# A change to a kernel

A Trainium2 kernel in raw Bass for eight cores. Each change is traced through the code before it is run; then its result is given, and at the end why.

## The reference

~~~python
import numpy as np
import jax
import jax.numpy as jnp
def _softmax(x, axis=-1):
    return jax.nn.softmax(x, axis=axis)
def _gelu(x):
    return jax.nn.gelu(x, approximate=True)
def _silu(x):
    return jax.nn.silu(x)
def _sigmoid(x):
    return jax.nn.sigmoid(x)
def _layernorm(x, axis=-1, eps=1e-5):
    m = jnp.mean(x, axis=axis, keepdims=True)
    v = jnp.var(x, axis=axis, keepdims=True)
    return (x - m) / jnp.sqrt(v + eps)
def _scatter_add(tgt, idx, src, axis=0):
    return tgt.at[idx].add(src)
def _segment_sum(src, seg, n):
    return jax.ops.segment_sum(src, seg, n)
kernel_name = 'mk_prb_d1_jaxref_1024_9348d3'
def setup_inputs(seed: int = 0):
    np.random.seed(seed)
    _w = jnp.asarray
    def _L0_attn_setup():
        import jax, jax.numpy as jnp
        import numpy as np
        import math
        D_MODEL, N_HEADS, D_K, D_C, D_HR = (1024, 8, 128, 32, 32)
        B, S = (4, 2048)
        key = jax.random.key(seed)
        ks = jax.random.split(key, 17)
        def lin(k, fan_in, fan_out):
            lim = 1.0 / math.sqrt(fan_in)
            kw, kb = jax.random.split(k)
            W = jax.random.uniform(kw, (fan_in, fan_out), jnp.float32, -lim, lim)
            b = jax.random.uniform(kb, (fan_out,), jnp.float32, -lim, lim)
            return (W, b)
        W_DQ, b_DQ = lin(ks[0], D_MODEL, D_C)
        W_UQ, b_UQ = lin(ks[1], D_C, N_HEADS * D_K)
        W_DKV, b_DKV = lin(ks[2], D_MODEL, D_C)
        W_UK, b_UK = lin(ks[3], D_C, N_HEADS * D_K)
        W_UV, b_UV = lin(ks[4], D_C, N_HEADS * D_K)
        W_QR, b_QR = lin(ks[5], D_C, N_HEADS * D_HR)
        W_KR, b_KR = lin(ks[6], D_MODEL, D_HR)
        W_O, b_O = lin(ks[7], N_HEADS * D_K, D_MODEL)
        h_t = jax.random.normal(ks[8], (B, S, D_MODEL), jnp.float32)
        return {'h_t': h_t, 'W_DQ': W_DQ, 'b_DQ': b_DQ, 'W_UQ': W_UQ, 'b_UQ': b_UQ, 'W_DKV': W_DKV, 'b_DKV': b_DKV, 'W_UK': W_UK, 'b_UK': b_UK, 'W_UV': W_UV, 'b_UV': b_UV, 'W_QR': W_QR, 'b_QR': b_QR, 'W_KR': W_KR, 'b_KR': b_KR, 'W_O': W_O, 'b_O': b_O}
    _L0_attn_in = _L0_attn_setup()
    def _L0_ffn_setup():
        import jax, jax.numpy as jnp
        import numpy as np
        B, T, D, E, FF, K = (4, 1024, 1024, 8, 2048, 2)
        SINKHORN_ITERS = 3
        def _sinkhorn(log_alpha, iters=SINKHORN_ITERS):
            for _ in range(iters):
                log_alpha = log_alpha - jax.nn.logsumexp(log_alpha, axis=-1, keepdims=True)
                log_alpha = log_alpha - jax.nn.logsumexp(log_alpha, axis=-2, keepdims=True)
            gates = jnp.exp(log_alpha)
            return gates / (jnp.sum(gates, axis=-1, keepdims=True) + 1e-08)
        key = jax.random.key(seed)
        ks = jax.random.split(key, 7)
        scale = 0.02
        return {'x': jax.random.normal(ks[0], (B, T, D), dtype=jnp.float32), 'router_w': jax.random.normal(ks[1], (E, D), dtype=jnp.float32) * scale, 'router_b': jnp.zeros((E,), dtype=jnp.float32), 'temperature': jnp.ones((1,), dtype=jnp.float32) * 0.5, 'wg': jax.random.normal(ks[2], (E, D, FF), dtype=jnp.float32) * scale, 'wp': jax.random.normal(ks[3], (E, D, FF), dtype=jnp.float32) * scale, 'wo': jax.random.normal(ks[4], (E, FF, D), dtype=jnp.float32) * scale}
    _L0_ffn_in = _L0_ffn_setup()
    _d = {
        "L0_attn_h_t": _L0_attn_in["h_t"],
        "L0_attn_W_DQ": _L0_attn_in["W_DQ"],
        "L0_attn_b_DQ": _L0_attn_in["b_DQ"],
        "L0_attn_W_UQ": _L0_attn_in["W_UQ"],
        "L0_attn_b_UQ": _L0_attn_in["b_UQ"],
        "L0_attn_W_DKV": _L0_attn_in["W_DKV"],
        "L0_attn_b_DKV": _L0_attn_in["b_DKV"],
        "L0_attn_W_UK": _L0_attn_in["W_UK"],
        "L0_attn_b_UK": _L0_attn_in["b_UK"],
        "L0_attn_W_UV": _L0_attn_in["W_UV"],
        "L0_attn_b_UV": _L0_attn_in["b_UV"],
        "L0_attn_W_QR": _L0_attn_in["W_QR"],
        "L0_attn_b_QR": _L0_attn_in["b_QR"],
        "L0_attn_W_KR": _L0_attn_in["W_KR"],
        "L0_attn_b_KR": _L0_attn_in["b_KR"],
        "L0_attn_W_O": _L0_attn_in["W_O"],
        "L0_attn_b_O": _L0_attn_in["b_O"],
        "L0_ffn_router_w": _L0_ffn_in["router_w"],
        "L0_ffn_router_b": _L0_ffn_in["router_b"],
        "L0_ffn_temperature": _L0_ffn_in["temperature"],
        "L0_ffn_wg": _L0_ffn_in["wg"],
        "L0_ffn_wp": _L0_ffn_in["wp"],
        "L0_ffn_wo": _L0_ffn_in["wo"],
    }
    _x0 = _d["L0_attn_h_t"]
    _d["L0_attn_h_t"] = jax.random.normal(jax.random.fold_in(jax.random.key(seed), 1), (8, 2048, 1024), dtype=_x0.dtype)
    del _x0
    return _d
def reference(L0_attn_h_t, L0_attn_W_DQ, L0_attn_b_DQ, L0_attn_W_UQ, L0_attn_b_UQ, L0_attn_W_DKV, L0_attn_b_DKV, L0_attn_W_UK, L0_attn_b_UK, L0_attn_W_UV, L0_attn_b_UV, L0_attn_W_QR, L0_attn_b_QR, L0_attn_W_KR, L0_attn_b_KR, L0_attn_W_O, L0_attn_b_O, L0_ffn_router_w, L0_ffn_router_b, L0_ffn_temperature, L0_ffn_wg, L0_ffn_wp, L0_ffn_wo):
    def _L0_attn_ref(h_t, W_DQ, b_DQ, W_UQ, b_UQ, W_DKV, b_DKV, W_UK, b_UK, W_UV, b_UV, W_QR, b_QR, W_KR, b_KR, W_O, b_O):
        import jax, jax.numpy as jnp
        import numpy as np
        import math
        D_MODEL, N_HEADS, D_K, D_C, D_HR = (1024, 8, 128, 32, 32)
        B, S = (4, 2048)
        b, s, _ = h_t.shape
        c_q = h_t @ W_DQ + b_DQ
        c_kv = h_t @ W_DKV + b_DKV
        q_c = (c_q @ W_UQ + b_UQ).reshape(b, s, N_HEADS, D_K).transpose(0, 2, 1, 3)
        k_c = (c_kv @ W_UK + b_UK).reshape(b, s, N_HEADS, D_K).transpose(0, 2, 1, 3)
        v_c = (c_kv @ W_UV + b_UV).reshape(b, s, N_HEADS, D_K).transpose(0, 2, 1, 3)
        q_r = (c_q @ W_QR + b_QR).reshape(b, s, N_HEADS, D_HR).transpose(0, 2, 1, 3)
        k_r = (h_t @ W_KR + b_KR)[:, None, :, :]
        k_r = jnp.broadcast_to(k_r, (b, N_HEADS, s, D_HR))
        q = jnp.concatenate([q_c, q_r], axis=-1)
        k = jnp.concatenate([k_c, k_r], axis=-1)
        scale = 1.0 / math.sqrt(D_K + D_HR)
        scores = jnp.einsum('bhsd,bhtd->bhst', q, k) * scale
        attn = jax.nn.softmax(scores, axis=-1)
        o = jnp.einsum('bhst,bhtd->bhsd', attn, v_c)
        o = o.transpose(0, 2, 1, 3).reshape(b, s, N_HEADS * D_K)
        return o @ W_O + b_O
    def _L0_ffn_ref(x, router_w, router_b, temperature, wg, wp, wo):
        import jax, jax.numpy as jnp
        import numpy as np
        B, T, D, E, FF, K = (4, 1024, 1024, 8, 2048, 2)
        SINKHORN_ITERS = 3
        def _sinkhorn(log_alpha, iters=SINKHORN_ITERS):
            for _ in range(iters):
                log_alpha = log_alpha - jax.nn.logsumexp(log_alpha, axis=-1, keepdims=True)
                log_alpha = log_alpha - jax.nn.logsumexp(log_alpha, axis=-2, keepdims=True)
            gates = jnp.exp(log_alpha)
            return gates / (jnp.sum(gates, axis=-1, keepdims=True) + 1e-08)
        temp = jnp.maximum(temperature, 0.1)
        scores = (jnp.einsum('btd,ed->bte', x, router_w) + router_b) / temp
        gates = _sinkhorn(scores)
        topk_vals, topk_idx = jax.lax.top_k(gates, K)
        topk_gates = topk_vals / (jnp.sum(topk_vals, axis=-1, keepdims=True) + 1e-08)
        g = jax.nn.relu(jnp.einsum('btd,edf->btef', x, wg))
        p = jnp.einsum('btd,edf->btef', x, wp)
        all_out = jnp.einsum('btef,efd->bted', g * p, wo)
        gathered = jnp.take_along_axis(all_out, topk_idx[..., None], axis=2)
        expert_out = jnp.sum(gathered * topk_gates[..., None], axis=2)
        return x + expert_out
    x = L0_attn_h_t
    xn = _layernorm(x, axis=-1)
    x = x + _L0_attn_ref(xn, L0_attn_W_DQ, L0_attn_b_DQ, L0_attn_W_UQ, L0_attn_b_UQ, L0_attn_W_DKV, L0_attn_b_DKV, L0_attn_W_UK, L0_attn_b_UK, L0_attn_W_UV, L0_attn_b_UV, L0_attn_W_QR, L0_attn_b_QR, L0_attn_W_KR, L0_attn_b_KR, L0_attn_W_O, L0_attn_b_O) + _L0_ffn_ref(xn, L0_ffn_router_w, L0_ffn_router_b, L0_ffn_temperature, L0_ffn_wg, L0_ffn_wp, L0_ffn_wo)
    return x
~~~

## The kernel

This version passes the check below. Parts that the changes do not touch are left out, as marked.

~~~python
import math
import contextlib
import numpy as np
import ml_dtypes
import concourse.bass as bass
import concourse.mybir as mybir
F32 = mybir.dt.float32
BF16 = mybir.dt.bfloat16
F16 = mybir.dt.float16
I32 = mybir.dt.int32
AF = mybir.ActivationFunctionType
ALU = mybir.AluOpType
AX = mybir.AxisListType
D = 1024
# ... lines 15 to 18 left out
E = 8
FF = 2048
EPS = 1e-5
SC = 1.0 / math.sqrt(DK + DHR)
# ... lines 23 to 36 stand in the diff
             + ["t_pre", "t_tr", "t_pj", "t_tm", "t_q", "t_s", "t_pv", "t_uz", "t_gt", "t_wp",
# ... lines 38 to 44 stand in the diff
GPOS = {"A1": 0, "A2": 1, "P1": 2, "P2": 3, "A3": 4, "P3": 5, "A4": 6}
GLEN = 7
A5POS = 3 * GLEN
RKPOS = A5POS + 10
LSPOS = RKPOS + 6
def gate_steps(n):
    out = []
    if n < 3 * GLEN:
        for nm, o in GPOS.items():
            if n % GLEN == o:
                out.append((nm, n // GLEN))
    if n == A5POS:
        out.append(("A5", 0))
    if n == RKPOS:
        out.append(("RK", 0))
    if n == LSPOS:
        out.append(("LS", 0))
# ... lines 62 to 64 left out
    nv = len([x for x in V_TILES if x <= i])
    return nv, i + 1 - nv
UNIT_OF = {_e: _e + 1 for _e in range(7)}
# ... lines 68 to 73 stand in the diff
    if e not in UNIT_OF:
        return []
    return list(range(K1 if e == 0 else 0, 16))
def next_unit(e):
    return UNIT_OF.get(e + 1)
def projected(e, ft):
    if e % 2 == 0 or ft not in YFT:
        return []
    i = 4 * (e // 2) + 2 * YFT.index(ft)
    return [i, i + 1]
def plan():
    where, before, last, order = {}, {}, {}, [0, 1, 2, 3]
    def use(u, allowed):
        k = [x for x in order if x in allowed][0]
        order.remove(k)
        order.append(k)
# ... lines 90 to 108 left out
        for ft in range(16):
# ... lines 110 to 127 left out
def freed(use):
# ... lines 129 to 151 left out
    if k == "G":
        return "s_relu", 16 * i + use[2] + 1
    if k == "P":
        return "v_h", 16 * i + use[2] + 1
    if JORD[use[2]] == 4:
        return "v_er", 2 * i + 1
    return "v_ea", 5 * i + use[2] + 1
def build_nc(T):
    NT = T // 128
    NB = T // 512
    WHERE, BEFORE = plan()
    nc = bass.Bass("TRN2", target_bir_lowering=False)
    dx = nc.dram_tensor("x", [T, D], F32, kind="ExternalInput").ap()
    dy = nc.dram_tensor("y", [T, D], F32, kind="ExternalOutput").ap()
    dw = {}
    for nm, shp in [("wo_attn", [H * DK, D]), ("wg", [E, D, FF]), ("wp", [E, D, FF]), ("wexp", [E, FF, D]),
# ... lines 168 to 177 stand in the diff
        for nm, shp, dt in [
            ("cb", [128, 512], BF16), ("cf", [128, KW], F32), ("tok", [128, NT, 1], F32), ("io", [128, 5], F16), ("rb16", [128, 2 * NT], F16),
            ("wcat", [128, 8, 104], BF16),
            ("rbB", [128, 8], F32), ("tmpB", [128, 4], F32), ("epsc", [128, 1], F32),
            ("P96", [128, T], BF16), ("kk2", [128, T], BF16), ("ckt", [128, NT, 32], BF16),
            ("Gt", [128, 8, 64], BF16), ("gcst", [128, 8], BF16), ("wpr", [128, 2, D], BF16), ("c0", [1, D], BF16),
            ("qt", [128, 2, 2, 512], BF16), ("Eb", [128, 4, 1024], BF16),
            ("ucp", [128, 512], F32), ("zcp", [128, 512], F32), ("rz", [128, 512], F32),
# ... lines 186 to 193 stand in the diff
            ("rl", [128, 2, CAP], BF16),
        ]:
            S[nm] = en(nc.sbuf_tensor("s_" + nm, shp, dt)).ap()
        pb = en(nc.psum_tensor("psum8", [128, 4096], F32)).ap()
        pbf = pb.bitcast(BF16)
        m = {s: en(nc.semaphore("sem_" + s)) for s in SEM_NAMES}
# ... lines 200 to 202 left out
        for q, nm in enumerate(("eyeb", "onesb", "ltri")):
# ... lines 204 to 206 left out
        S["ec"] = S["cf"][:, KE:KE + 24].rearrange("p (k e) -> p k e", k=3)
        S["bcat"] = S["cf"][0:96, KB:KB + 1]
# ... lines 209 to 217 stand in the diff
        xbk = [S["xT"][:, :, 0:512], S["Eb"].rearrange("p a b -> p (a b)")[:, 0:4096].rearrange(
            "p (c t) -> p c t", c=8)]
        pre = S["yg"].rearrange("p a b -> p (a b)").bitcast(BF16)
# ... lines 221 to 224 left out
        lav = S["la"].rearrange("p (i e) -> p i e", e=8)
        gexv = S["gex"].rearrange("p (i e) -> p i e", e=8)
# ... lines 227 to 230 left out
        oh1 = S["oh"][:, 0, :].rearrange("p (i e) -> p i e", e=8)
        oh2 = S["oh"][:, 1, :].rearrange("p (i e) -> p i e", e=8)
        obh = S["yg"].rearrange("p a b -> p (a b)").bitcast(F16)[:, 0:4096].rearrange("p (b j) -> p b j", j=32)
# ... lines 234 to 238 left out
        gk = S["gk"].rearrange("p (i e) -> p i e", e=8)
# ... lines 240 to 258 left out
        def _(q):
# ... lines 260 to 263 left out
            q.dma_start(out=S["cb"], in_=dw["pb"]).then_inc(m["qc"], 16)
            q.dma_start(out=S["cf"], in_=dw["pk"][:, 0:KW]).then_inc(m["qc2"], 16)
            q.dma_start(out=wst, in_=dw["pk"][:, KW:KF].rearrange("p (k w) -> p k w", k=3)).then_inc(m["qc2"], 16)
            for i in range(2, XSLOTS):
                load_x(i)
# ... lines 269 to 280 stand in the diff
                    i = 4 * b + k
                    q.dma_start(out=yg[k], in_=dy[i * 128:(i + 1) * 128, :]).then_inc(m["al%d" % k], 16)
                for k in range(4):
                    i = 4 * b + k
                    q.wait_ge(m["v_y"], i + 1)
                    q.dma_start(out=dy[i * 128:(i + 1) * 128, :], in_=yg[k]).then_inc(m["as"], 16)
            q.wait_ge(m["yi"], 16 * NT)
            q.wait_ge(m["as"], 16 * NT)
            q.wait_ge(m["sc"], 80 * E)
            q.wait_ge(m["v_fl"], 1)
            bad = q.value_load(S["fl"][0:1, 1:2])
            with q.If(bad > 0):
                q.wait_ge(m["r_sl"], 8)
                q.dma_start(out=dxs2.rearrange("(j p) d -> p j d", p=128),
                            in_=rzr.unsqueeze(1).broadcast_to([128, E * REG // 128, D])).then_inc(m["r_z"], 16)
# ... lines 296 to 300 left out
                for b in range(E * 4):
# ... lines 302 to 305 left out
                    for j in range(4):
                        n = 4 * b + j
                        q.wait_ge(m["r_so"], n + 1)
                        q.dma_start(out=dor2[n * 128:(n + 1) * 128, :], in_=S["yg"][:, 0, :]).then_inc(m["r_st"], 16)
                for i in range(NT):
# ... lines 311 to 314 left out
                    q.dma_start(out=dy[i * 128:(i + 1) * 128, :], in_=rgx[:, 0, :]).then_inc(m["r_y"], 16)
                q.wait_ge(m["r_y"], 16 * NT)
        @block.gpsimd
        def _(g):
            g.memset(warm, 0.0).then_inc(m["p_wm"], 1)
            g.dma_start(out=pre[0:33, 0:4096], in_=dw["pw"]).then_inc(m["qk"], 16)
            g.dma_start(out=S["c0"], in_=dw["bo"].rearrange("(o d) -> o d", o=1)).then_inc(m["qk"], 16)
            g.dma_start(out=S["Gt"][64:97, :, 32:64], in_=dw["pq"].rearrange("p (h c) -> p h c", h=8)).then_inc(m["qk"], 16)
            def load_w(e, i):
                w = NW * e + i
                dst = ring[:, w % NW, :]
                if i < 8:
                    hf, gp, ch = i // 4, (i % 4) // 2, i % 2
                    if e >= 1:
                        g.wait_ge(m["t_p" if gp else "t_g"], 16 * (e - 1) + 8 * hf + 8)
                    src = dw["wp" if gp else "wg"][e, :, hf * 1024:(hf + 1) * 1024]
                    g.dma_start(out=dst.rearrange("p (c f) -> p c f", c=4),
                                in_=src.rearrange("(p c) f -> p c f", c=8)[:, 4 * ch:4 * ch + 4, :]).then_inc(m["w%d" % i], 16)
                else:
                    k = i - 8
                    if e >= 1:
                        if k < 3:
                            g.wait_ge(m["t_wf"], 3 * (e - 1) + k + 1)
                        else:
                            g.wait_ge(m["t_o"], 5 * e)
# ... lines 340 to 370 stand in the diff
                        g.wait_ge(m["yg%d" % j], 16 * (e + 1))
                g.wait_ge(m["v_ea"], 5 * e + q + 1)
                j = JORD[q]
                r = 128 if j < 4 else 32
                off = bass.IndirectOffsetOnAxis(ap=S["lsts"][0:r, 5 * e + j:5 * e + j + 1], axis=0)
                g.indirect_dma_start(out=dy, out_offset=off, in_=yg[j][0:r, :], in_offset=None,
                                     bounds_check=T - 1, oob_is_err=False).then_inc(m["sc"], 16)
            for i in range(NT):
                g.wait_ge(m["s_xn"], i + 1)
                g.tensor_scalar(xin[:, i % XSLOTS, :], xin[:, i % XSLOTS, :], S["rsd"][:, i, 1:2], S["nmr"][:, i:i + 1],
                                ALU.mult, ALU.add).then_inc(m["p_r"], 1)
                if i == 0:
                    g.wait_ge(m["qc"], 16)
                    g.tensor_copy(iobj, iob.unsqueeze(2).broadcast_to([128, 128, 32])).then_inc(m["p_mv"], 1)
# ... lines 385 to 391 left out
            load_w(0, 3)
            g.wait_ge(m["w2"], 16)
            g.wait_ge(m["yi"], 16 * NT)
            load_w(0, 4)
            load_w(0, 5)
            g.wait_ge(m["t_pj"], NB)
            g.wait_ge(m["v_tk"], 1)
            g.wait_ge(m["v_t"], 18)
            g.tensor_tensor(oev.rearrange("p (k i) e -> p k i e", k=2),
                            S["oh"].rearrange("p k (i e) -> p k i e", e=8),
                            S["tok"].unsqueeze(1).broadcast_to([128, 2, NT, 8]), ALU.mult).then_inc(m["p_mv"], 1)
            g.wait_ge(m["p_mv"], 2)
            g.wait_ge(m["v_g"], 40)
            g.tensor_tensor(obv[:, 0:NT, :].rearrange("p j (e a) -> p j e a", a=5),
# ... lines 406 to 431 stand in the diff
                if e + 1 < E:
                    for i in range(8, NW):
                        load_w(e + 1, i)
            g.wait_ge(m["v_fl"], 1)
            bad = g.value_load(S["fl"][0:1, 1:2])
            with g.If(bad > 0):
                g.wait_ge(m["r_z"], 16)
                for i in range(NT):
                    g.wait_ge(m["r_xn"], i + 1)
                    for k in range(2):
                        g.indirect_dma_start(out=dxs2, out_offset=bass.IndirectOffsetOnAxis(ap=rsl[:, k, i:i + 1], axis=0),
                                             in_=rxn, in_offset=None).then_inc(m["r_sc"], 16)
                for b in range(E * 4):
# ... lines 445 to 458 left out
                g.wait_ge(m["r_st"], 16 * E * 16)
                for i in range(NT):
                    if i >= 1:
                        g.wait_ge(m["r_vy"], i)
                    for k in range(2):
                        g.indirect_dma_start(out=rgg[:, k, :], out_offset=None, in_=dor2,
                                             in_offset=bass.IndirectOffsetOnAxis(ap=rsl[:, k, i:i + 1], axis=0)
                                             ).then_inc(m["r_g"], 16)
                    g.wait_ge(m["r_x"], 16 * (NT + i + 1))
                    g.tensor_scalar(rgx[:, 0, :], rgx[:, 0, :], S["rsd"][:, i, 1:2], S["nmr"][:, i:i + 1],
                                    ALU.mult, ALU.add).then_inc(m["r_pr"], 1)
        @block.tensor
        def _(t):
# ... lines 472 to 685 left out
            def up(e, ft, i, nm, sem):
                k = take((nm, e, ft))
                for c in range(8):
# ... lines 689 to 691 left out
                    wt = ring[:, wi, :].rearrange("p (c f) -> p c f", c=4)
# ... lines 693 to 696 left out
            def down(e, q):
                k = take(("O", e, q))
                j = JORD[q]
                for f in range(16):
# ... lines 701 to 704 left out
                    wt = ring[:, 8 + f // 4, :].rearrange("p (f d) -> p f d", f=4)
# ... lines 706 to 712 left out
            def down_rest(e, q):
                k = take(("O", e, q))
                for f4 in range(4):
                    wt = ring[:, 8 + f4, :].rearrange("p (f d) -> p f d", f=4)
# ... lines 717 to 761 left out
            with t.If(bad > 0):
                for b in range(E * 4):
# ... lines 764 to 771 left out
                    for ft in range(16):
# ... lines 773 to 777 left out
                        for i, sem in ((0, "r_tg"), (1, "r_tp")):
                            wt = rwc[:, i, :].rearrange("p (c f) -> p c f", c=8)
# ... lines 780 to 785 left out
                    for j in range(4):
# ... lines 787 to 789 left out
                        for f in range(16):
                            wt = rwc[:, 2 + f // 4, :].rearrange("p (f d) -> p f d", f=4)
# ... lines 792 to 834 left out
        def _(v):
# ... lines 836 to 961 left out
                done(v.tensor_tensor(S["selb"].rearrange("p (i e) -> p i e", e=8), oh1, oh2, ALU.add))
# ... lines 963 to 975 left out
            def ranks_of(k):
                o = k * 1024
                v.wait_ge(m["t_gt"], 10)
                rk = pb[:, o:o + 128].rearrange("p (i e) -> p i e", e=8)
                v.tensor_tensor(gexv, oh1, rk, ALU.mult).then_inc(m["v_g"], 1)
                v.tensor_tensor(lav, oh2, rk, ALU.mult).then_inc(m["v_g"], 1)
                v.tensor_copy(S["rk"], pb[:, o:o + 128]).then_inc(m["v_t"], 1)
                v.reduce_max(gs[0:1, 0, 7:8], pb[0:1, o + 512:o + 520], axis=AX.X).then_inc(m["v_t"], 1)
                r, a = S["rab"][:, 0], S["rab"][:, 1]
                v.wait_ge(m["v_g"], 32)
                v.reduce_sum(r[:, 0, :].unsqueeze(2), gexv, axis=AX.X).then_inc(m["v_g"], 1)
                v.reduce_sum(r[:, 1, :].unsqueeze(2), lav, axis=AX.X).then_inc(m["v_g"], 1)
                v.wait_ge(m["v_t"], 27)
                v.tensor_copy(S["fl"][0:1, 0:1], gs[0:1, 0, 7:8]).then_inc(m["v_t"], 1)
                v.wait_ge(m["v_g"], 34)
                v.tensor_scalar(a, r, 128.0, None, ALU.is_ge).then_inc(m["v_g"], 1)
                for q in range(3):
                    v.wait_ge(m["v_g"], 35 + q)
                    v.scalar_tensor_tensor(a, r, 128.0 * (q + 2), a, ALU.is_ge, ALU.add).then_inc(m["v_g"], 1)
# ... lines 995 to 1004 left out
                v.tensor_tensor(obh, iobj, rb.unsqueeze(1).broadcast_to([128, 128, 2 * NT]), ALU.is_equal
                                ).then_inc(m["v_ob"], 1)
                v.wait_ge(m["v_g"], 40)
                v.tensor_tensor(obv[:, NT:2 * NT, :].rearrange("p j (e a) -> p j e a", a=5),
                                oev[:, NT:2 * NT, :].unsqueeze(3).broadcast_to([128, NT, 8, 5]),
                                oa[:, NT:2 * NT, :].unsqueeze(2).broadcast_to([128, NT, 8, 5]), ALU.mult
                                ).then_inc(m["v_ob"], 1)
            def lists_of(k):
                o = k * 1024
                v.wait_ge(m["t_gt"], 11)
                v.tensor_scalar(S["lst"], pb[:, o:o + 40], -1.0, 0.0, ALU.add, ALU.max).then_inc(m["v_ls"], 1)
            def scatter_lists(k):
                o = k * 1024
                v.tensor_scalar(S["lz"], pb[:, o:o + 40], 0.0, float(2 * T), ALU.is_equal, ALU.mult).then_inc(m["v_ls"], 1)
# ... lines 1019 to 1029 stand in the diff
            def copy_unit(u):
                v.wait_ge(m["t_pv"], 16 * (u + 1))
                v.wait_ge(m["v_un"], u)
# ... lines 1033 to 1035 left out
            def finish_unit(u):
# ... lines 1037 to 1039 left out
                else:
                    v.wait_ge(m["s_uz"], 2)
                v.reciprocal(S["rz"], S["zcp"]).then_inc(m["v_rz"], 1)
                v.wait_ge(m["v_rz"], 2 * u + 1)
                v.tensor_tensor(S["un"][:, gg, qb * 512:(qb + 1) * 512], S["ucp"], S["rz"], ALU.mult
                                ).then_inc(m["v_un"], 1)
                v.reduce_max(S["zst"][:, u:u + 1], S["zcp"], axis=AX.X)
                v.tensor_reduce(S["zst"][:, 8 + u:9 + u], S["zcp"], axis=AX.X, op=ALU.min).then_inc(m["v_rz"], 1)
            def add_expert(e, q):
# ... lines 1049 to 1061 stand in the diff
                    v.scalar_tensor_tensor(yt, rs[0:32, :], w, yt, ALU.mult, ALU.add).then_inc(m["v_er"], 1)
                    v.wait_ge(m["v_er"], 2 * e + 2)
                    v.scalar_tensor_tensor(yt, rs[32:64, :], w, yt, ALU.mult, ALU.add).then_inc(m["v_ea"], 1)
            def add_projection(i):
                v.wait_ge(m["al%d" % (i % 4)], 16 * (i // 4 + 1))
                v.wait_ge(m["t_y"], i + 1)
                v.tensor_tensor(yg[i % 4], yg[i % 4], slot(WHERE[("Y", i)]), ALU.add).then_inc(m["v_y"], 1)
            def gating(n2):
                for nm, it in gate_steps(n2):
                    if nm == "A1":
                        v.wait_ge(m["s_g"], 4 * it + 1)
                        v.reduce_sum(gs[:, :, 1:2], gexv, axis=AX.X).then_inc(m["v_g"], 1)
                    if nm == "A2":
                        v.wait_ge(m["s_g"], 4 * it + 2)
                        v.tensor_tensor(lav, lav, gs[:, :, 2:3].broadcast_to([128, NT, 8]), ALU.subtract
                                        ).then_inc(m["v_g"], 1)
                        v.wait_ge(m["v_g"], 10 * it + 4)
                        v.reduce_max(cs[:, 0, :], laT, axis=AX.X).then_inc(m["v_g"], 1)
                    if nm == "P1":
                        o = WHERE[(nm, it)] * 1024
                        v.wait_ge(m["t_gt"], 3 * it + 1)
                        v.reduce_max(gs[0:8, 0, 3:4], pb[0:8, o:o + 128], axis=AX.X).then_inc(m["v_g"], 1)
                        v.wait_ge(m["v_g"], 10 * it + 6)
                        v.tensor_scalar(cs[0:8, 1, :], S["eyef"][0:8, 0:8], gs[0:8, 0, 3:4], None, ALU.mult
                                        ).then_inc(m["v_g"], 1)
                    if nm == "P2":
                        o = WHERE[(nm, it)] * 1024
                        v.wait_ge(m["t_gt"], 3 * it + 2)
                        v.tensor_tensor(lav, lav, pb[:, o:o + 8].unsqueeze(1).broadcast_to([128, NT, 8]),
                                        ALU.subtract).then_inc(m["v_g"], 1)
                    if nm == "A3":
                        v.wait_ge(m["s_g"], 4 * it + 3)
                        v.reduce_sum(cs[:, 2, :], gexT, axis=AX.X).then_inc(m["v_g"], 1)
                    if nm == "A4":
                        v.wait_ge(m["s_g"], 4 * it + 4)
                        v.tensor_tensor(lav, lav, cs[:, 3, :].unsqueeze(1).broadcast_to([128, NT, 8]),
                                        ALU.subtract).then_inc(m["v_g"], 1)
                        if it < 2:
# ... lines 1100 to 1105 stand in the diff
                        lists_of(WHERE[(nm, it)])
            def weights(i):
                k = WHERE[("W", i)]
                v.wait_ge(m["t_wp"], i + 1)
                if i < 2:
                    v.tensor_copy(S["wpr"][:, i, :], slot(k)).then_inc(m["v_pre"], 1)
                else:
                    v.wait_ge(m["qk"], 3 * 16)
                    for dh in range(2):
                        v.tensor_tensor(S["c0"][:, dh * 512:(dh + 1) * 512], bank(2 * k + dh)[0:1, :],
                                        S["c0"][:, dh * 512:(dh + 1) * 512], ALU.add).then_inc(m["v_pre"], 1)
# ... lines 1117 to 1132 left out
            def range_sums():
                v.reduce_max(cs[:, 0, 0:1], S["zst"][:, 0:8], axis=AX.X).then_inc(m["v_zf"], 1)
                v.tensor_reduce(cs[:, 0, 1:2], S["zst"][:, 8:16], axis=AX.X, op=ALU.min).then_inc(m["v_zf"], 1)
                v.wait_ge(m["v_zf"], 2)
                v.tensor_scalar(cs[:, 0, 0:1], cs[:, 0, 0:1], ZMAX, None, ALU.is_gt)
                v.tensor_scalar(cs[:, 0, 2:3], cs[:, 0, 1:2], 1.0 / ZMAX, None, ALU.is_lt).then_inc(m["v_fl2"], 1)
                v.wait_ge(m["v_fl2"], 1)
                v.tensor_tensor(cs[:, 0, 3:4], cs[:, 0, 0:1], cs[:, 0, 2:3], ALU.add).then_inc(m["v_zf"], 1)
            def set_flag():
                v.tensor_scalar(gs[0:1, 0, 6:7], gs[0:1, 0, 7:8], float(CAP), None, ALU.is_gt).then_inc(m["v_fl2"], 1)
                v.wait_ge(m["t_zf"], 1)
                v.wait_ge(m["v_fl2"], 2)
# ... lines 1145 to 1153 stand in the diff
                    n = 16 * e + ft
                    v.wait_ge(m["s_relu"], n + 1)
                    v.wait_ge(m["t_p"], n + 1)
                    v.tensor_tensor(hT[:, ft, :].rearrange("p (a b) -> p a b", a=2),
                                    S["rl"][:, n % 2, :].rearrange("p (a b) -> p a b", a=2),
                                    slot(k).rearrange("p (a b) -> p a b", a=2)[:, :, 0:HC], ALU.mult
                                    ).then_inc(m["v_h"], 1)
                    if e == 0 and ft in WFT:
                        weights(WFT.index(ft))
                    for i in projected(e, ft):
                        add_projection(i)
                    if e + 1 == E and ft == 10:
                        range_sums()
                for q in range(5):
                    add_expert(e, q)
                    if q == 2 and next_unit(e) is not None:
                        evac_q(next_unit(e), WHERE[("Q", next_unit(e))])
# ... lines 1171 to 1176 stand in the diff
                        copy_unit(UNIT_OF[e])
                    if q == 2 and e in UNIT_OF:
# ... lines 1179 to 1181 left out
            with v.If(bad > 0):
                v.wait_ge(m["sc"], 80 * E)
                v.memset(rzr, 0.0).then_inc(m["r_sl"], 1)
                v.memset(rrl, 1.0).then_inc(m["r_sl"], 1)
                v.tensor_tensor(gk, S["rk"].rearrange("p (i e) -> p i e", e=8),
                                S["ec"][:, 2:3, :].broadcast_to([128, NT, 8]), ALU.add).then_inc(m["r_sl"], 1)
                v.wait_ge(m["r_sl"], 3)
                v.tensor_tensor(gexv, oh1, gk, ALU.mult).then_inc(m["r_sl"], 1)
                v.tensor_tensor(lav, oh2, gk, ALU.mult).then_inc(m["r_sl"], 1)
                v.wait_ge(m["r_sl"], 5)
                v.reduce_sum(gs[:, :, 0:1], gexv, axis=AX.X).then_inc(m["r_sl"], 1)
                v.reduce_sum(gs[:, :, 1:2], lav, axis=AX.X).then_inc(m["r_sl"], 1)
                v.wait_ge(m["r_sl"], 7)
                v.tensor_copy(rsl.rearrange("p k i -> p i k"), gs[:, :, 0:2]).then_inc(m["r_sl"], 1)
                for b in range(E * 4):
# ... lines 1197 to 1200 left out
                    for ft in range(16):
# ... lines 1202 to 1204 left out
                        v.tensor_tensor(hT[:, ft, 0:512], S["rl"][:, 0, 0:512], bank(1), ALU.mult).then_inc(m["r_vh"], 1)
                for i in range(NT):
                    for h in range(H):
# ... lines 1208 to 1212 left out
                        v.reduce_max(rst[:, 0:1], pb[:, 0:T], axis=AX.X).then_inc(m["r_vz"], 1)
                        v.wait_ge(m["r_vz"], 2 * n + 1)
                        v.tensor_scalar(rst[:, 1:2], rst[:, 0:1], -SC, None, ALU.mult).then_inc(m["r_vm"], 1)
# ... lines 1216 to 1239 left out
        def _(s):
# ... lines 1241 to 1276 left out
            def exp(n2):
# ... lines 1278 to 1280 left out
                s.activation(out=S["Eb"][:, n2 % 4, :], in_=slot(WHERE[("S", n2)]), func=AF.Exp, scale=SC
                             ).then_inc(m["s_ex"], 1)
            def gating(n2):
                for nm, it in gate_steps(n2):
                    if nm == "A1":
                        s.wait_ge(m["v_g"], 10 * it + 2)
                        s.activation(out=S["gex"], in_=S["la"], func=AF.Exp).then_inc(m["s_g"], 1)
                    if nm == "A2":
                        s.wait_ge(m["v_g"], 10 * it + 3)
                        s.activation(out=gs[:, :, 2:3].squeeze(2), in_=gs[:, :, 1:2].squeeze(2), func=AF.Ln
                                     ).then_inc(m["s_g"], 1)
                    if nm == "A3":
                        s.wait_ge(m["v_g"], 10 * it + 8)
                        s.activation(out=S["gex"], in_=S["la"], func=AF.Exp).then_inc(m["s_g"], 1)
                    if nm == "A4":
                        o = WHERE[("P3", it)] * 1024
                        s.wait_ge(m["t_gt"], 3 * it + 3)
                        s.activation(out=cs[:, 3, :], in_=pb[:, o:o + 8], func=AF.Ln).then_inc(m["s_g"], 1)
                    if nm == "A5":
                        s.wait_ge(m["v_g"], 30)
                        s.activation(out=S["gex"], in_=S["la"], func=AF.Exp).then_inc(m["s_g"], 1)
            for n2 in range(32 + 2 * K1):
                exp(n2)
                gating(n2)
                if n2 == 33:
                    s.wait_ge(m["t_pv"], 16)
                    s.activation(out=S["ucp"], in_=bank(6), func=AF.Copy).then_inc(m["s_uz"], 1)
                    s.activation(out=S["zcp"], in_=bank(7), func=AF.Copy).then_inc(m["s_uz"], 1)
            for e in range(E):
                u = UNIT_OF.get(e)
                kts = key_tiles(e)
                for ft in range(16):
                    k = WHERE[("G", e, ft)]
                    n = 16 * e + ft
                    s.wait_ge(m["t_g"], n + 1)
                    if n >= 2:
                        s.wait_ge(m["v_h"], n - 1)
                    s.activation(out=S["rl"][:, n % 2, :].rearrange("p (a b) -> p a b", a=2),
                                 in_=slot(k).rearrange("p (a b) -> p a b", a=2)[:, :, 0:HC], func=AF.Relu
                                 ).then_inc(m["s_relu"], 1)
                    if ft < len(kts):
                        exp(32 * u + 2 * kts[ft])
                        exp(32 * u + 2 * kts[ft] + 1)
                q = JORD.index(4)
# ... lines 1325 to 1330 stand in the diff
            with s.If(bad > 0):
                s.wait_ge(m["r_sl"], 8)
# ... lines 1333 to 1338 left out
                for b in range(E * 4):
# ... lines 1340 to 1345 left out
                    for j in range(4):
# ... lines 1347 to 1350 left out
                        s.activation(out=S["yg"][:, 0, :], in_=pb[:, 2 * 512:4 * 512], func=AF.Copy).then_inc(m["r_so"], 1)
# ... lines 1352 to 1390 left out
def kernel(**inputs):
    from concourse.bass_utils import run_bass_kernel_spmd
    x = np.asarray(inputs["L0_attn_h_t"], np.float32)
    B, T, _ = x.shape
# ... lines 1395 to 1398 left out
~~~

## The check

Each version is built for the chip and then run in the instruction-level simulator with its race detector on. The run must end, and the outputs must be finite and agree with the reference within bounds. A version can fail by a data race, a semaphore race, a deadlock, NaN or inf, wrong values, a read of memory that it has not written, or a refusal by the build. The simulator fills memory that was never written with NaN and refuses most reads of bytes that still belong to an earlier tile. The race detector takes semaphore waits and drains, with what follows from them, as order. Queue order serves between TensorE's matmuls and transposes, except in the row-tile case below; on another engine it does not order a compute instruction's write after an earlier compute instruction's read, whatever the distance. It also counts as data races, when nothing orders them, two engines on one PSUM bank and 32-partition quadrant, reads included; two matmuls from different row tiles of one tiling mode into one bank and quadrant; and two Pool instructions in which different Q7 cores both read or both write the same 16 partitions, the cores being counted from each operand's start partition. A wait on an engine's compute instruction covers its earlier compute instructions. Most reads of SBUF or PSUM bytes last written under another tensor's name are refused, padding included.

## Change 1, to the kernel above

~~~diff
--- before.py
+++ after.py
@@ -23,14 +23,14 @@
 CAP = 544
 HC = CAP // 2
 REG = 2048
-ZMAX = 1e25
-ROWS = E * CAP
+ZMAX = 1.0
+RW = D + 2 * E
 NW = 12
 KB, KR, KT, KE, KV, KP, KI, KO, KW = 0, 1, 9, 10, 34, 50, 51, 179, 307
 KF = KW + 768
 BF = ml_dtypes.bfloat16
 XSLOTS = 12
-SEM_NAMES = (["qc", "qk", "qwo", "qc2", "xw", "xs", "yi", "wt", "wl", "sc", "as"]
+SEM_NAMES = (["qc", "qk", "qwo", "qc2", "xw", "xs", "yi", "wt", "sc", "as"]
              + ["x%d" % i for i in range(XSLOTS)]
              + ["al%d" % i for i in range(4)] + ["yg%d" % i for i in range(5)]
              + ["w%d" % i for i in range(NW)]
@@ -38,7 +38,7 @@
                 "t_x", "t_g", "t_p", "t_o", "t_wf", "t_y",
                 "v_pre", "v_st", "v_nm", "v_tr", "v_tm", "v_q", "v_uz", "v_rz", "v_un", "v_g", "v_t",
                 "v_h", "v_x", "v_ea", "v_y", "v_wt",  "v_zf", "v_wc", "v_rt", "v_ob", "v_ls", "p_mv", "p_wm", "v_tk", "s_tr", "v_fl", "v_fl2", "t_zf",
-                "s_sd", "s_xn", "s_pj", "s_ex", "s_g", "s_relu", "s_uz", "v_er", "s_rs", "p_r"]
+                "s_sd", "s_xn", "s_pj", "s_ex", "s_g", "s_relu", "s_uz", "v_er", "v_wl", "s_rs", "p_r"]
              + ["r_z", "r_x", "r_xn", "r_sc", "r_sl", "r_xs", "r_w", "r_wo", "r_tx", "r_vx", "r_tg", "r_tp", "r_sr", "r_vh",
                 "r_to", "r_so", "r_st", "r_tq", "r_vq", "r_ts", "r_vm", "r_se", "r_te", "r_ve", "r_tu", "r_vz",
                 "r_vu", "r_tn", "r_vn", "r_ty", "r_g", "r_pr", "r_vc", "r_vy", "r_y"])
@@ -68,6 +68,7 @@
 K1 = 8
 JORD = (0, 4, 1, 2, 3)
 XAT = ((0, 1), (), (2, 3), (4,), ())
+GFT = ((1, 2, 3, 4, 5), (10, 11, 12, 13, 14))
 WFT = (7, 8, 9)
 YFT = (5, 6)
 def key_tiles(e):
@@ -168,10 +169,9 @@
                     ("pw", [33, 4 * D]), ("pq", [33, H * DHR]), ("bo", [D]), ("pk", [128, KF])]:
         dw[nm] = nc.dram_tensor(nm, shp, F32, kind="ExternalInput").ap()
     dw["pb"] = nc.dram_tensor("pb", [128, 512], BF16, kind="ExternalInput").ap()
-    dxn = nc.dram_tensor("xn_rows", [T, D], BF16, kind="Internal").ap()
+    dxn = nc.dram_tensor("xn_rows", [T, RW], BF16, kind="Internal").ap()
     dxs2 = nc.dram_tensor("xs_all", [E * REG, D], BF16, kind="Internal").ap()
     dor2 = nc.dram_tensor("out_all", [E * REG, D], F32, kind="Internal").ap()
-    dwt = nc.dram_tensor("w_rows", [T, E], F32, kind="Internal").ap()
     with contextlib.ExitStack() as stack:
         en = stack.enter_context
         S = {}
@@ -186,8 +186,8 @@
             ("un", [128, 2, T], BF16), ("zst", [128, 16], F32),
             ("bst", [128, 4, 12], F32), ("mv", [128, NT, 2], F32), ("rsd", [128, NT, 2], F32), ("nmr", [128, NT], F32),
             ("la", [128, 128], F32), ("gex", [128, 128], F32), ("gs", [128, 16, 8], F32), ("cs", [128, 4, 8], F32),
-            ("oh", [128, 2, 128], F32), ("gk", [128, 128], F32), ("selb", [128, 128], BF16), ("rk", [128, 128], F32),
-            ("lst", [128, 40], I32), ("lsts", [128, 40], I32), ("lz", [128, 40], F32), ("wl", [128, 2, 5, E], F32),
+            ("oh", [128, 2, 128], F32), ("gk", [128, 128], F32), ("wr", [128, 128], F32), ("selb", [128, 128], BF16), ("rk", [128, 128], F32),
+            ("lst", [128, 40], I32), ("lsts", [128, 40], I32), ("lz", [128, 40], F32), ("wl", [128, 2, 5], F32),
             ("rab", [128, 2, 2, NT], F32), ("w12", [128, 2, NT], F32), ("cnt", [128, 8], BF16), ("fl", [1, 4], I32),
             ("xT", [128, 8, CAP], BF16), ("yg", [128, 4, D], F32),
             ("moe", [128, 16 * D], BF16), ("ring", [128, NW, 4096], BF16),
@@ -209,9 +209,10 @@
         wst = S["un"][:, 1, :].bitcast(F32)[:, 0:768].rearrange("p (k w) -> p k w", k=3)
         xn = S["moe"].rearrange("p (i d) -> p i d", i=NT)
         hT = S["moe"][:, 0:16 * CAP].rearrange("p (f t) -> p f t", f=16)
-        xsb = S["moe"][:, 16 * CAP:16 * CAP + 5 * D].rearrange("p (j d) -> p j d", j=5)
+        xsb = S["moe"][:, 16 * CAP:16 * CAP + 5 * RW].rearrange("p (j d) -> p j d", j=5)
+        xsw = S["moe"][:, 16 * CAP:16 * CAP + 5 * RW].bitcast(F32).rearrange("p (j d) -> p j d", j=5)[:, :, D // 2:]
         yg = [S["yg"][:, j, :] for j in range(4)]
-        yg.append(S["moe"][:, 16 * CAP + 5 * D:16 * CAP + 7 * D].bitcast(F32))
+        yg.append(S["moe"][:, 16 * CAP + 5 * RW:16 * CAP + 5 * RW + 2 * D].bitcast(F32))
         rs = S["moe"][0:64, 16 * CAP:16 * CAP + 2 * D].bitcast(F32)
         WO = ring[:, 8:10, :].rearrange("p a (c d) -> p (a c) d", d=D)
         xin = ring[:, 4:10, :].rearrange("p a b -> p (a b)").bitcast(F32).rearrange("p (s d) -> p s d", s=XSLOTS)
@@ -269,12 +270,13 @@
             for i in range(NT):
                 q.wait_ge(m["p_r"], i + 1)
                 q.dma_start(out=dy[i * 128:(i + 1) * 128, :], in_=xin[:, i % XSLOTS, :]).then_inc(m["yi"], 16)
-                q.dma_start(out=dxn[i * 128:(i + 1) * 128, :], in_=xn[:, i, :]).then_inc(m["xw"], 16)
+                q.dma_start(out=dxn[i * 128:(i + 1) * 128, 0:D], in_=xn[:, i, :]).then_inc(m["xw"], 16)
                 if i + XSLOTS < NT:
                     q.wait_ge(m["yi"], 16 * (i + 1))
                     load_x(i + XSLOTS)
             q.wait_ge(m["v_wt"], 3)
-            q.dma_start(out=dwt.rearrange("(i p) e -> p i e", p=128), in_=gexv).then_inc(m["wt"], 16)
+            q.dma_start(out=dxn.rearrange("(i p) w -> p i w", p=128)[:, :, D:RW],
+                        in_=S["wr"].bitcast(BF16).rearrange("p (i w) -> p i w", i=NT)).then_inc(m["wt"], 16)
             for b in range(NB):
                 q.wait_ge(m["sc"], 80 * (2 * b + 1))
                 for k in range(4):
@@ -340,31 +342,25 @@
                     src = dw["wexp"][e, k * 512:(k + 1) * 512, :]
                     g.dma_start(out=dst.rearrange("p (f d) -> p f d", f=4),
                                 in_=src.rearrange("(f p) d -> p f d", p=128)).then_inc(m["w%d" % i], 16)
-            def gather_x(e):
-                if e >= 1:
+            def gather_x(e, j):
+                if j == 0 and e >= 1:
                     g.wait_ge(m["t_x"], 5 * e)
-                if e >= 2:
+                if j == 0 and e >= 2:
                     g.wait_ge(m["v_ea"], 5 * (e - 2) + 2)
-                for j in range(5):
-                    r = 128 if j < 4 else 32
-                    g.indirect_dma_start(out=xsb[0:r, j, :], out_offset=None, in_=dxn,
-                                         in_offset=bass.IndirectOffsetOnAxis(ap=S["lst"][0:r, 5 * e + j:5 * e + j + 1], axis=0)
-                                         ).then_inc(m["xs"], 16)
-            def gather_y(e):
-                if e >= 1:
+                r = 128 if j < 4 else 32
+                off = bass.IndirectOffsetOnAxis(ap=S["lst"][0:r, 5 * e + j:5 * e + j + 1], axis=0)
+                g.indirect_dma_start(out=xsb[0:r, j, :], out_offset=None, in_=dxn, in_offset=off
+                                     ).then_inc(m["xs"], 16)
+            def gather_y(e, q):
+                if q == 0 and e >= 1:
                     g.wait_ge(m["sc"], 80 * e)
-                if e % 2 == 1:
+                if q == 0 and e % 2 == 1:
                     g.wait_ge(m["as"], 64 * (e // 2 + 1))
-                for j in JORD:
-                    r = 128 if j < 4 else 32
-                    off = bass.IndirectOffsetOnAxis(ap=S["lst"][0:r, 5 * e + j:5 * e + j + 1], axis=0)
-                    g.indirect_dma_start(out=S["wl"][0:r, e % 2, j, :], out_offset=None, in_=dwt, in_offset=off
-                                         ).then_inc(m["wl"], 16)
-                for j in JORD:
-                    r = 128 if j < 4 else 32
-                    off = bass.IndirectOffsetOnAxis(ap=S["lst"][0:r, 5 * e + j:5 * e + j + 1], axis=0)
-                    g.indirect_dma_start(out=yg[j][0:r, :], out_offset=None, in_=dy, in_offset=off
-                                         ).then_inc(m["yg%d" % j], 16)
+                j = JORD[q]
+                r = 128 if j < 4 else 32
+                off = bass.IndirectOffsetOnAxis(ap=S["lst"][0:r, 5 * e + j:5 * e + j + 1], axis=0)
+                g.indirect_dma_start(out=yg[j][0:r, :], out_offset=None, in_=dy, in_offset=off
+                                     ).then_inc(m["yg%d" % j], 16)
             def scatter_y(e, q):
                 if q == 0:
                     for j in range(5):
@@ -406,26 +402,34 @@
                             oev[:, 0:NT, :].unsqueeze(3).broadcast_to([128, NT, 8, 5]),
                             oa[:, 0:NT, :].unsqueeze(2).broadcast_to([128, NT, 8, 5]), ALU.mult).then_inc(m["p_mv"], 1)
             g.wait_ge(m["xw"], NT * 16)
+            g.wait_ge(m["wt"], 16)
             g.wait_ge(m["v_ls"], 1)
-            gather_x(0)
+            for j in range(5):
+                gather_x(0, j)
             g.dma_start(out=WO, in_=dw["wo_attn"].rearrange("(c p) d -> p c d", p=128)).then_inc(m["qwo"], 16)
             load_w(0, 6)
             load_w(0, 7)
             load_w(0, 10)
             load_w(0, 11)
-            g.wait_ge(m["t_wp"], 3)
-            load_w(0, 8)
-            load_w(0, 9)
-            g.wait_ge(m["wt"], 16)
-            g.wait_ge(m["v_ls"], 3)
-            gather_y(0)
             for e in range(E):
+                xft, yft = (GFT[1], GFT[0]) if e in (2, 4, 6) else GFT
+                for ft in range(16):
+                    if ft == 8 and e + 1 < E:
+                        for i in range(4):
+                            load_w(e + 1, i)
+                    if e == 0 and ft == 9:
+                        g.wait_ge(m["t_wp"], 3)
+                        load_w(0, 8)
+                        load_w(0, 9)
+                        g.wait_ge(m["v_ls"], 3)
+                    if ft in xft and e + 1 < E:
+                        g.wait_ge(m["t_g"], 16 * e + ft)
+                        gather_x(e + 1, xft.index(ft))
+                    if ft in yft:
+                        g.wait_ge(m["t_g"], 16 * e + ft)
+                        gather_y(e, yft.index(ft))
                 if e + 1 < E:
-                    gather_x(e + 1)
-                if e >= 1:
-                    gather_y(e)
-                if e + 1 < E:
-                    for i in range(8):
+                    for i in range(4, 8):
                         load_w(e + 1, i)
                 for q in range(5):
                     scatter_y(e, q)
@@ -1019,11 +1023,13 @@
                 v.wait_ge(m["v_ls"], 2)
                 v.scalar_tensor_tensor(S["lsts"], pb[:, o:o + 40], -1.0, S["lz"], ALU.add, ALU.add).then_inc(m["v_ls"], 1)
             def weight_rows():
-                for k, (oh, dst) in enumerate(((oh1, gexv), (oh2, lav))):
+                wr = S["wr"].rearrange("p (i e) -> p i e", e=8)
+                v.wait_ge(m["v_t"], 25)
+                for k, (oh, dst) in enumerate(((oh1, wr), (oh2, gk))):
                     v.tensor_tensor(dst, oh, S["w12"][:, k, :].unsqueeze(2).broadcast_to([128, NT, 8]), ALU.mult
                                     ).then_inc(m["v_wt"], 1)
                 v.wait_ge(m["v_wt"], 2)
-                v.tensor_tensor(gexv, gexv, lav, ALU.add).then_inc(m["v_wt"], 1)
+                v.tensor_tensor(wr, wr, gk, ALU.add).then_inc(m["v_wt"], 1)
             def evac_q(u, k):
                 v.wait_ge(m["t_q"], u + 1)
                 v.tensor_copy(S["qt"][:, u % 2, :, :].rearrange("p a b -> p (a b)"), slot(k)).then_inc(m["v_q"], 1)
@@ -1049,13 +1055,13 @@
                 j = JORD[q]
                 ps = slot(WHERE[("O", e, q)])
                 v.wait_ge(m["t_o"], 5 * e + q + 1)
-                v.wait_ge(m["wl"], 80 * (e + 1))
+                v.wait_ge(m["v_wl"], 2 * e + 2)
                 v.wait_ge(m["yg%d" % j], 16 * (e + 1))
                 if j < 4:
-                    v.scalar_tensor_tensor(yg[j], ps, S["wl"][:, e % 2, j, e:e + 1], yg[j], ALU.mult, ALU.add
+                    v.scalar_tensor_tensor(yg[j], ps, S["wl"][:, e % 2, j:j + 1], yg[j], ALU.mult, ALU.add
                                            ).then_inc(m["v_ea"], 1)
                 else:
-                    w, yt = S["wl"][0:32, e % 2, j, e:e + 1], yg[j][0:32, :]
+                    w, yt = S["wl"][0:32, e % 2, j:j + 1], yg[j][0:32, :]
                     v.wait_ge(m["s_rs"], e + 1)
                     v.tensor_tensor(rs, rs, ps[0:64, :], ALU.add).then_inc(m["v_er"], 1)
                     v.wait_ge(m["v_er"], 2 * e + 1)
@@ -1100,6 +1106,7 @@
                             d1(it + 1)
                     if nm == "A5":
                         top2()
+                        weight_rows()
                     if nm == "RK":
                         ranks_of(WHERE[(nm, it)])
                     if nm == "LS":
@@ -1145,9 +1152,12 @@
                 v.tensor_tensor(gs[0:1, 0, 5:6], gs[0:1, 0, 6:7], bank(6)[0:1, 0:1], ALU.add).then_inc(m["v_fl2"], 1)
                 v.wait_ge(m["v_fl2"], 3)
                 v.tensor_scalar(S["fl"][0:1, 1:2], gs[0:1, 0, 5:6], 1.0, None, ALU.min).then_inc(m["v_fl"], 1)
+            def slot_weights(e):
+                v.tensor_copy(S["wl"][:, e % 2, 0:4].unsqueeze(2), xsw[:, 0:4, e:e + 1]).then_inc(m["v_wl"], 1)
+                v.tensor_copy(S["wl"][0:32, e % 2, 4:5], xsw[0:32, 4, e:e + 1]).then_inc(m["v_wl"], 1)
             for j in range(5):
                 evac_rows(0, j)
-            weight_rows()
+            slot_weights(0)
             for e in range(E):
                 for ft in range(16):
                     k = WHERE[("P", e, ft)]
@@ -1171,6 +1181,8 @@
                     if e + 1 < E:
                         for j in XAT[q]:
                             evac_rows(e + 1, j)
+                            if j == 0:
+                                slot_weights(e + 1)
                     elif q == 0:
                         set_flag()
                     if q == 0 and e in UNIT_OF:
@@ -1325,6 +1337,7 @@
                 s.wait_ge(m["t_o"], 5 * e + q + 1)
                 if e + 1 < E:
                     s.wait_ge(m["t_x"], 5 * (e + 1) + 2)
+                    s.wait_ge(m["v_wl"], 2 * (e + 2))
                 s.activation(out=rs, in_=slot(WHERE[("O", e, q)])[64:128, :], func=AF.Copy).then_inc(m["s_rs"], 1)
             s.wait_ge(m["v_fl"], 1)
             bad = s.value_load(S["fl"][0:1, 1:2])
~~~

### Trace

1. Hunks in order.
 - Constants: `ZMAX` 1e25 to 1.0, `ROWS` dropped, `RW = D + 2 * E` = 1040.
 - Semaphores: "wl" dropped, "v_wl" added.
 - `GFT` added, with gather positions 1..5 and 10..14.
 - DRAM: `dxn` becomes [T, 1040] and `dwt` goes.
 - SBUF: "wr" added (512 B), "wl" shrinks from 320 to 40 B.
 - Views in "moe": `xsb` gets 1040-wide rows, `xsw` is added, `yg[4]` moves.
 - Sync queue: `dxn` columns 0:D, then columns D:RW from "wr".
 - Pool: `gather_x` and `gather_y` are split per row tile and paced by `t_g`; `load_w` is split.
 - Vector: `weight_rows` moves into step A5, `slot_weights` is added, `add_expert` reads the compact "wl".
 - Scalar: a wait on `v_wl` before `rs` is written.

2. Views. 16*544 = 8704. `xsb` covers 8704 to 13904 in bf16 elements, and `yg[4]` covers 13904 to 15952, inside 16384. As fp32, 5200/2 = 2600 = 5*520; `[:, :, D // 2:]` takes columns 512..519, which are eight weights. The byte start 17408 is a multiple of 4. Net SBUF growth is 512 - 280 = 232 B.

3. Weight production. Does `weight_rows` read `w12` too early? It waits `v_t` 25. `ranks_of` later adds two increments and waits 27, so 25 is what `top2` leaves behind. It now writes "wr" and `gk`, not `gexv` and `lav`, so the later ranks do not clobber the weights. `v_wt` reaches 3, sync waits 3, and the write carries `wt` += 16. Sync's earlier waits concern only row preparation, so no cycle appears. The two DMAs into `dxn` touch disjoint columns, and Pool waits `xw` NT*16 and `wt` 16 before `gather_x(0, 0)`. Every byte of a row is written by then.

4. Weights into "wl". `slot_weights(0)` follows the five `evac_rows(0, j)`; the evacuations rest on transposes that read all five gathered tiles. `slot_weights(e+1)` runs after `j == 0` at q = 0 but reads tiles 0..4. Whether the transpose of tile 0 waits for all five gathers stands in TensorE lines left out. `v_wl` is 2 after expert 0 and 2e+2 for expert e, matching `v.wait_ge(m["v_wl"], 2 * e + 2)`. The half `e % 2` is rewritten for e+2 during expert e+1, after Vector's own adds for e, with waits between.

5. `rs` overlay. `rs` covers 8704..10752 on partitions 0..63, including tile 0's weight columns 9728..9743. Can Scalar overwrite them before they are copied out? Scalar in expert e waits `v_wl` 2*(e+2), which `slot_weights(e+1)` reaches at q = 0. The `rs` write serves q = 1, and Vector waits `s_rs` only at q = 1. The overlay is ordered and does not deadlock.

6. Gathers over `xsb`. Is each rewrite ordered after Vector's read of the previous expert's weights? Middle trip, e = 1: xft = (1,..,5), and `gather_x(2, 0)` waits `t_x` 10 and `v_ea` 5*0+2 = 2. `v_ea` 2 comes from `add_expert(0, 1)`, after `slot_weights(1)` in Vector's stream, so that read is covered. Last trip, e = 6: xft = (10,..,14), and `gather_x(7, 0)` waits `v_ea` 27, from `add_expert(5, 1)`, after `slot_weights(6)`. Covered also.

7. First trip, e = 0: `(GFT[1], GFT[0]) if e in (2,4,6) else GFT` gives xft = (1,2,3,4,5). At ft = 1 Pool waits `t_g` 1, then `gather_x(1, 0)` adds `g.wait_ge(m["t_x"], 5 * e)` = 5. The `v_ea` wait needs e >= 2 and is absent. The DMA writes `xsb[0:128, 0, :]`, all 1040 columns. Vector's `v.tensor_copy(S["wl"][:, 0, 0:4]..., xsw[:, 0:4, 0:1])` reads tile 0's weight column in the same bytes, 9728 onward.

8. Does `t_g` 1 imply that copy finished? `t_g` 1 is the end of gate group G(0,0), which needs the evacuated xT. The evacuations come before `slot_weights(0)` in Vector's stream, so they do not cover it. The copy's only signal is `v_wl`, waited on by Vector and Scalar alone; the diff adds no `v_wl` wait to TensorE. The first later Vector signal is `v_h` 1, which itself needs `s_relu` 1 and hence `t_g` 1, so G(0,0) cannot be waiting for it. Slots that G(0,0) reuses were released by earlier work. `t_x` 5 is only the transposes.

9. Do Pool's earlier waits help? `v_ls` 1, `xw`, `wt` and `p_mv` all precede the row evacuation, and `load_w(0, 6)`, `load_w(0, 7)`, `load_w(0, 10)` and `load_w(0, 11)` add none. The read and the DMA write therefore have no ordering between them. Tile 1, on `t_g` 2, is in the same position unless a slot wait on `v_h` intervenes. Previously the early `gather_x(1)` was safe, since only TensorE read `xsb` and `t_x` 5 closed that.

10. `gather_y`. At e = 1 yft = (10,..,14); it waits `sc` 80 and `as` 64. Projections 0..3 run at ft 5 and 6 of expert 1, after sync's reload behind `sc` 80, so `as` 64 is reachable. At e = 2 it runs at ft 1..5 after `sc` 160, while sync's next reload waits `sc` 240. For e = 0, loads 8 and 9 wait `t_wp` 3, produced around ft 9, before the down matmuls. `load_w(e+1, 0..3)` at ft 8 waits 16*e+8 groups, which do not need those loads. No cycle found.

11. `ZMAX` = 1.0. `range_sums` compares the softmax denominators, sums of exponentials over 2048 keys, with 1.0, so the flag should rise and the If branches recompute the output. Printed parts wait `sc` 80*E and rebuild `gk`; most of that path is left out, so it is an added risk without a traced fault. It runs after the place in step 7.

12. Weighing. The main finding is the write-after-read between `slot_weights(0)` on Vector and `gather_x(1, 0)` on Pool's DMA queue: no semaphore chain orders it, on any schedule, and it is met early in expert 0. The recompute path comes later and is mostly unseen. The forecast is a data race; the remaining doubt lies in left-out TensorE lines.

Verdict before the run: it fails with a data race (chance of passing: 17 in 100).

### Result

The version produced NaN or inf.

~~~text
NonfiniteError: s_wr has 19 nan elements, 0.0579833984375%
~~~

## Trying a fix

The message counts 19 NaN in `s_wr`; 0.0579833984375% makes the total 32768, which is 128 * 256: the tile's 128 fp32 columns read as bf16. The line `in_=S["wr"].bitcast(BF16)` does that. A weight's low 16 mantissa bits then stand alone, and about one pattern in 256 has an all-ones exponent; two weights for each of 2048 tokens give about 16. The weights themselves need not be NaN. `gather_x` has the same slip, reading whole rows of `dxn` as bf16. A repair has to move the bits as fp32 throughout: a pair of finite bf16 is a finite fp32, since the upper half holds the exponent. Declaring `dxn` fp32 serves both writes and the gather. The missing `v_wl` wait of steps 7 and 8 is mended as well.

~~~diff
--- before.py
+++ after.py
@@ -170,5 +170,5 @@
         dw[nm] = nc.dram_tensor(nm, shp, F32, kind="ExternalInput").ap()
     dw["pb"] = nc.dram_tensor("pb", [128, 512], BF16, kind="ExternalInput").ap()
-    dxn = nc.dram_tensor("xn_rows", [T, RW], BF16, kind="Internal").ap()
+    dxn = nc.dram_tensor("xn_rows", [T, RW // 2], F32, kind="Internal").ap()
     dxs2 = nc.dram_tensor("xs_all", [E * REG, D], BF16, kind="Internal").ap()
     dor2 = nc.dram_tensor("out_all", [E * REG, D], F32, kind="Internal").ap()
@@ -211,5 +211,7 @@
         hT = S["moe"][:, 0:16 * CAP].rearrange("p (f t) -> p f t", f=16)
         xsb = S["moe"][:, 16 * CAP:16 * CAP + 5 * RW].rearrange("p (j d) -> p j d", j=5)
-        xsw = S["moe"][:, 16 * CAP:16 * CAP + 5 * RW].bitcast(F32).rearrange("p (j d) -> p j d", j=5)[:, :, D // 2:]
+        xnf = S["moe"].bitcast(F32).rearrange("p (i d) -> p i d", i=NT)
+        xsf = S["moe"][:, 16 * CAP:16 * CAP + 5 * RW].bitcast(F32).rearrange("p (j d) -> p j d", j=5)
+        xsw = xsf[:, :, D // 2:]
         yg = [S["yg"][:, j, :] for j in range(4)]
         yg.append(S["moe"][:, 16 * CAP + 5 * RW:16 * CAP + 5 * RW + 2 * D].bitcast(F32))
@@ -271,11 +273,11 @@
                 q.wait_ge(m["p_r"], i + 1)
                 q.dma_start(out=dy[i * 128:(i + 1) * 128, :], in_=xin[:, i % XSLOTS, :]).then_inc(m["yi"], 16)
-                q.dma_start(out=dxn[i * 128:(i + 1) * 128, 0:D], in_=xn[:, i, :]).then_inc(m["xw"], 16)
+                q.dma_start(out=dxn[i * 128:(i + 1) * 128, 0:D // 2], in_=xnf[:, i, :]).then_inc(m["xw"], 16)
                 if i + XSLOTS < NT:
                     q.wait_ge(m["yi"], 16 * (i + 1))
                     load_x(i + XSLOTS)
             q.wait_ge(m["v_wt"], 3)
-            q.dma_start(out=dxn.rearrange("(i p) w -> p i w", p=128)[:, :, D:RW],
-                        in_=S["wr"].bitcast(BF16).rearrange("p (i w) -> p i w", i=NT)).then_inc(m["wt"], 16)
+            q.dma_start(out=dxn.rearrange("(i p) w -> p i w", p=128)[:, :, D // 2:RW // 2],
+                        in_=S["wr"].rearrange("p (i w) -> p i w", i=NT)).then_inc(m["wt"], 16)
             for b in range(NB):
                 q.wait_ge(m["sc"], 80 * (2 * b + 1))
@@ -346,9 +348,10 @@
                 if j == 0 and e >= 1:
                     g.wait_ge(m["t_x"], 5 * e)
+                    g.wait_ge(m["v_wl"], 2 * e)
                 if j == 0 and e >= 2:
                     g.wait_ge(m["v_ea"], 5 * (e - 2) + 2)
                 r = 128 if j < 4 else 32
                 off = bass.IndirectOffsetOnAxis(ap=S["lst"][0:r, 5 * e + j:5 * e + j + 1], axis=0)
-                g.indirect_dma_start(out=xsb[0:r, j, :], out_offset=None, in_=dxn, in_offset=off
+                g.indirect_dma_start(out=xsf[0:r, j, :], out_offset=None, in_=dxn, in_offset=off
                                      ).then_inc(m["xs"], 16)
             def gather_y(e, q):
~~~

With both sides fp32, no DMA reads a lone low half, rows keep their 2080 bytes, and nothing is cast. `slot_weights(e - 1)` brings `v_wl` to 2 * e before `gather_x(e, 0)` needs it, and `slot_weights(e)` cannot run before that gather, so the wait adds neither a cycle nor a semaphore race. The remaining risk is the recompute path that `ZMAX` 1.0 turns on and left-out lines that may use `dxn`. Passing is more likely than not. Chance of passing: 73 in 100.

The patched version passed the check.

The run confirms the dtype account and ends in a pass with `ZMAX` still 1.0; it was not run on a chip. The fp32 views move the same bytes, so they only quiet the check; no part of the change is given up. That a repair "has to move the bits as fp32 throughout" is more than the run shows: it shows that fp32 views are enough. The `v_wl` wait orders gather 1 alone: from e = 2, `v_ea` already did. No run tested it alone. "`slot_weights(e)` cannot run before that gather" rests on left-out TensorE lines.

## Why change 1 failed

A finiteness check judges the dtype that a DMA operand shows. Before the change the weights went from `gexv` through `dwt` to "wl" as F32, apart from the bf16 rows. The Trainium skill's DMA page makes a cast depend on source and destination dtypes that differ. Here both were BF16, a plain copy, so by that page a chip would move the bits unchanged and only the checker objects (not run).

The trace in hindsight. The figures of step 2 are right, and the fault is what steps 2 and 3 left out. Step 2 passed the views on sizes and alignment, and step 3 followed the "wr" write only for semaphores and disjoint columns. Neither asked what `S["wr"].bitcast(BF16)` shows a finiteness check. The printed declaration `("wr", [128, 128], F32)` beside that bitcast and the BF16 `dxn` would have raised the question. This DMA also comes before any gather, since Pool waits `wt` 16 before `gather_x(0, 0)`, so its failure is met before the race that was forecast. Step 12 thus forecast the wrong failure, and the doubt that it placed in left-out TensorE lines lay in a printed bitcast.

The race of steps 7 to 9 is well argued from the printed lines. The failing run stopped earlier, and the patched version adds `g.wait_ge(m["v_wl"], 2 * e)`, which is 2 for `gather_x(1, 0)`, so no run showed the race itself. Step 11's concern about `ZMAX` = 1.0 did not come true: the patched version keeps that value and passes. No message shows whether the flag rose.

To carry over. When a change packs fp32 data into a bf16 row buffer through a bitcast, check which dtype each DMA operand shows the simulator's finiteness check, because fp32 low halves can read as NaN in bf16.
